# A change to a kernel

A Trainium2 kernel in raw Bass. Each change is traced through the code before it is run; then its result is given, and at the end why.

## The inputs

From the reference program:

~~~python
kernel_name = 'mk_adaln_ffn_d1_seqx_r2_20b41e'
_drawn_inputs = setup_inputs
def setup_inputs(seed: int=0):
    np.random.seed(seed)
    _w = jnp.asarray
    def _rec_inputs():
        import jax
        import jax.numpy as jnp
        _rk = jax.random.key(seed)
        x = -0.000125 + 0.9999 * jax.random.normal(jax.random.fold_in(_rk, 1), (128, 128, 1024), jnp.float32)
        _lenS = 128 - jax.random.randint(jax.random.fold_in(_rk, 7), (128,), 0, max(1, 128 // 4) + 1, jnp.int32)
        _lenS2 = 128 - jax.random.randint(jax.random.fold_in(_rk, 8), (128,), 0, max(1, 128 // 4) + 1, jnp.int32)
        itok_B_0_7 = jax.random.randint(jax.random.fold_in(_rk, 11), (128,), 0, 8, jnp.int32)
        fside_8xS_0 = -0.00162727 + 0.0609077 * jax.random.normal(jax.random.fold_in(_rk, 12), (8, 128), jnp.float32)
        return (x, itok_B_0_7, fside_8xS_0)
    x, itok_B_0_7, fside_8xS_0 = _rec_inputs()
    def _L0_cond_setup():
        import jax, jax.numpy as jnp
        import numpy as np
        B, C, T = (64, 128, 1024)
        D, N = (128, 8)
        key = jax.random.key(seed)
        k_x, k_s, k_w, k_b = jax.random.split(key, 4)
        scale = 1.0 / np.sqrt(C)
        x = jax.random.normal(k_x, (B, C, T), dtype=jnp.float32)
        subjects = jax.random.randint(k_s, (B,), 0, N, dtype=jnp.int64)
        weights = jax.random.normal(k_w, (N, C, D), dtype=jnp.float32) * scale
        bias = jax.random.normal(k_b, (N, D), dtype=jnp.float32) * scale
        return {'x': x, 'subjects': subjects, 'weights': weights, 'bias': bias}
    _L0_cond_all = _L0_cond_setup()
    _L0_cond_in = {k: v for k, v in _L0_cond_all.items() if k in ('weights',)}
    del _L0_cond_all
    def _L0_ffn_setup():
        import jax, jax.numpy as jnp
        import numpy as np
        D_IN = 1024
        D_OUT = 1024
        EPS = 1e-05
        key = jax.random.key(seed)
        k_x, k_w = jax.random.split(key)
        x = jax.random.normal(k_x, (8, 1024, D_IN), dtype=jnp.float32)
        weight = jax.random.normal(k_w, (D_OUT, D_IN), dtype=jnp.float32)
        gamma = jnp.ones((D_OUT,), dtype=jnp.float32)
        beta = jnp.zeros((D_OUT,), dtype=jnp.float32)
        ln_weight = jnp.ones((D_IN,), dtype=jnp.float32)
        ln_bias = jnp.zeros((D_IN,), dtype=jnp.float32)
        return {'x': x, 'weight': weight, 'gamma': gamma, 'beta': beta, 'ln_weight': ln_weight, 'ln_bias': ln_bias}
    _L0_ffn_all = _L0_ffn_setup()
    _L0_ffn_in = {k: v for k, v in _L0_ffn_all.items() if k in ('weight', 'gamma', 'beta', 'ln_weight', 'ln_bias')}
    del _L0_ffn_all
    return {'x': x, 'itok_B_0_7': itok_B_0_7, 'fside_8xS_0': fside_8xS_0, 'L0_cond_weights': _L0_cond_in['weights'], 'L0_ffn_weight': _L0_ffn_in['weight'], 'L0_ffn_gamma': _L0_ffn_in['gamma'], 'L0_ffn_beta': _L0_ffn_in['beta'], 'L0_ffn_ln_weight': _L0_ffn_in['ln_weight'], 'L0_ffn_ln_bias': _L0_ffn_in['ln_bias']}
def setup_inputs(seed=0):
    import zlib
    import numpy as np
    out = dict(_drawn_inputs(seed))
    spreads = {'L0_ffn_gamma': (1.0, 0.2),
     'L0_ffn_beta': (0.0, 0.1),
     'L0_ffn_ln_weight': (1.0, 0.2),
     'L0_ffn_ln_bias': (0.0, 0.1)}
    factors = {}
    for name, (base, spread) in spreads.items():
        noise = np.random.default_rng([zlib.crc32(name.encode()), seed]).standard_normal(out[name].shape)
        drawn = base * np.exp(spread * noise) if base else spread * noise
        out[name] = jnp.asarray(drawn.astype(out[name].dtype))
    for name, factor in factors.items():
        out[name] = (out[name] * factor).astype(out[name].dtype)
    return out
~~~

## The kernel

This version passes the check below.

~~~python
import math
from contextlib import ExitStack
import numpy as np
import concourse.bass as bass
from concourse import mybir
B, C, T = 128, 128, 1024
S = 8
P = 128
K = T // P
HALF = 512
Q = 32
NQ = P // Q
EPS = 1e-5
UNROLL = 4
LATE = 16
DOTS = 2
APART = 4
def adaln_ffn(nc, x, subject, bias, cond_w, weight, gamma, beta, ln_w, ln_b, out):
    f32, f32r, bf16 = mybir.dt.float32, mybir.dt.float32r, mybir.dt.bfloat16
    ACT, ALU, AX = mybir.ActivationFunctionType, mybir.AluOpType, mybir.AxisListType
    ctx = ExitStack()
    with ctx:
        def sb(name, shape, dt=f32):
            return ctx.enter_context(nc.sbuf_tensor(name, shape, dt))
        def ps(name, shape, dt=f32):
            return ctx.enter_context(nc.psum_tensor(name, shape, dt))
        def sem(name):
            return ctx.enter_context(nc.semaphore(name))
        signT = sb("signT", [P, K, T], f32r)
        subj_w = sb("subj_w", [P, S, C])
        bias_dev = sb("bias_dev", [P, S, C])
        out_gain = sb("out_gain", [P, T])
        out_shift = sb("out_shift", [P, T])
        lnw_t = sb("lnw_t", [P, K])
        w_max_pairs = sb("w_max_pairs", [P, K // 2])
        subj_id = sb("subj_id", [1, B], mybir.dt.int32)
        neg_half = sb("neg_half", [P, 1])
        ident = sb("ident", [P, P], bf16)
        w_max = sb("w_max", [P, K])
        w_max_row = sb("w_max_row", [P, 1])
        w_max_all = sb("w_max_all", [P, 1])
        w_rows = sb("w_rows", [P, K, T])
        w_sign = sb("w_sign", [P, K, T], bf16)
        xs = sb("xs", [P, UNROLL, T])
        xc = sb("xc", [P, 2, T])
        x_copy = sb("x_copy", [P, T])
        x_sum = sb("x_sum", [P, 2])
        x_mean_neg = sb("x_mean_neg", [P, 2])
        h = sb("h", [P, 2, T])
        hw = sb("hw", [P, 2, T])
        hi = sb("hi", [P, 2, T], f32r)
        lo = sb("lo", [P, 2, T], f32r)
        sq = sb("sq", [P, T])
        rstd = sb("rstd", [P, 2])
        scaled = sb("scaled", [P, T])
        ys = sb("ys", [P, 2, T])
        sq_turn = sb("sq_turn", [P, T // Q])
        sq_group = sb("sq_group", [P, NQ])
        sq_own = sb("sq_own", [P, NQ + 1])
        var_eps = sb("var_eps", [P, 1])
        w_max_wide = sb("w_max_wide", [P, Q])
        w_max_turn = sb("w_max_turn", [P, Q])
        lnb_dot = sb("lnb_dot", [P, Q])
        lnb_turn = sb("lnb_turn", [P, Q])
        lnb_row = w_rows[:, 0, :]
        lnb_signed = w_rows[:, 1, :]
        beta_row = w_rows[:, 2, :]
        w_max_rows = w_rows[:, 3, 0:P]
        bias_row = ys[0:1, 0, :]
        one_row = ys[0:1, 1, 0:P]
        w_max_dram = nc.dram_tensor("w_max_dram", (NQ, Q), f32).ap()
        lnb_dram = nc.dram_tensor("lnb_dram", (K, NQ, Q), f32).ap()
        sq_dram = nc.dram_tensor("sq_dram", (NQ, Q, NQ), f32).ap()
        big_ps = ps("big_ps", [P, 2, T])
        h_ps = ps("h_ps", [P, T])
        idle_in = sb("idle_in", [P, HALF], bf16)
        idle_ps = ps("idle_ps", [P, HALF])
        turn_ps = [big_ps[:, n // 2, (n % 2) * HALF:(n % 2 + 1) * HALF].bitcast(bf16)
                   .rearrange("p (k o) -> p k o", k=K) for n in range(4)]
        x_loaded = [sem(f"x_loaded{n}") for n in range(UNROLL)]
        y_stored = [sem(f"y_stored{n}") for n in range(2)]
        w_loaded = [sem(f"w_loaded{n}") for n in range(K)]
        subj_w_loaded = sem("subj_w_loaded")
        bias_loaded = sem("bias_loaded")
        lnw_loaded = sem("lnw_loaded")
        lnb_loaded = sem("lnb_loaded")
        subj_id_loaded = sem("subj_id_loaded")
        gamma_loaded = sem("gamma_loaded")
        beta_loaded = sem("beta_loaded")
        one_made = sem("one_made")
        idle_cleared = sem("idle_cleared")
        bias_spread = sem("bias_spread")
        const_made = sem("const_made")
        eps_made = sem("eps_made")
        signed = sem("signed")
        turned = sem("turned")
        kept = sem("kept")
        w_max_step = sem("w_max_step")
        w_max_put = sem("w_max_put")
        w_max_got = sem("w_max_got")
        w_max_done = sem("w_max_done")
        bias_step = sem("bias_step")
        gain_done = sem("gain_done")
        sums_cleared = sem("sums_cleared")
        lnb_step = sem("lnb_step")
        shift_step = sem("shift_step")
        lnb_put = sem("lnb_put")
        lnb_got = sem("lnb_got")
        late_shifted = sem("late_shifted")
        summed = sem("summed")
        mean_done = sem("mean_done")
        centred = sem("centred")
        projected = sem("projected")
        h_done = sem("h_done")
        squared = sem("squared")
        hw_done = sem("hw_done")
        hi_done = sem("hi_done")
        lo_done = sem("lo_done")
        sq_turned = sem("sq_turned")
        sq_grouped = sem("sq_grouped")
        sq_put = sem("sq_put")
        own_free = sem("own_free")
        sq_got = sem("sq_got")
        var_done = sem("var_done")
        rstd_done = sem("rstd_done")
        big_done = sem("big_done")
        big_read = sem("big_read")
        shifted = sem("shifted")
        y_done = sem("y_done")
        last_half_done = sem("last_half_done")
        last_half_scaled = sem("last_half_scaled")
        last_half_y_done = sem("last_half_y_done")
        block = ctx.enter_context(nc.Block())
        @block.sync
        def _(sp):
            def load(b, slot):
                sp.dma_start(xs[:, slot, :], x[bass.ds(b, 1), :, :].rearrange("b c t -> c (b t)"))\
                  .then_inc(x_loaded[slot], 16)
            def store(b, buf):
                sp.wait_ge(y_done, b + 1)
                sp.dma_start(out[bass.ds(b, 1), :, :].rearrange("b c t -> c (b t)"), ys[:, buf, :])\
                  .then_inc(y_stored[buf], 16)
            def regroup_squares(b, first=False):
                sp.wait_ge(sq_grouped, b + 1)
                sp.dma_start(sq_dram.rearrange("g d q -> (g d) q"), sq_group[:]).then_inc(sq_put, 16)
                if not first:
                    sp.wait_ge(var_done, b)
                    sp.sem_inc(own_free, 1)
                sp.wait_ge(sq_put, 16 * (b + 1))
                for q in range(NQ):
                    sp.dma_start(sq_own[q * Q:(q + 1) * Q, 0:NQ], sq_dram[:, :, q].rearrange("g d -> d g"),
                                 allow_slow_non_contiguous=True).then_inc(sq_got, 16)
            def load_weights(j):
                sp.dma_start(w_rows[:, j, :], weight[j * P:(j + 1) * P, :]).then_inc(w_loaded[j], 16)
            load_weights(0)
            load_weights(1)
            load(0, 0)
            sp.dma_start(subj_w[:], cond_w.rearrange("s c d -> c s d")).then_inc(subj_w_loaded, 16)
            for j in range(2, K):
                load_weights(j)
            load(1, 1)
            sp.dma_start(out_gain[:], gamma.partition_broadcast(P)).then_inc(gamma_loaded, 16)
            load(2, 2)
            load(3, 3)
            sp.wait_ge(w_max_step, 1)
            sp.wait_ge(signed, 1)
            sp.dma_start(lnb_row, ln_b.partition_broadcast(P)).then_inc(lnb_loaded, 16)
            sp.wait_ge(w_max_step, 3)
            sp.wait_ge(signed, 3)
            sp.dma_start(beta_row, beta.partition_broadcast(P)).then_inc(beta_loaded, 16)
            sp.wait_ge(eps_made, 1)
            regroup_squares(0, first=True)
            sp.wait_ge(w_max_step, K + 2)
            sp.dma_start(w_max_dram, w_max_turn[0:P:Q, :]).then_inc(w_max_put, 16)
            sp.wait_ge(w_max_put, 16)
            sp.wait_ge(signed, 4)
            sp.dma_start(w_max_rows, w_max_dram.rearrange("q d -> (q d)").partition_broadcast(P))\
              .then_inc(w_max_got, 16)
            sp.wait_ge(sq_got, 16 * NQ)
            regroup_squares(1)
            def turn_around(b, slot):
                store(b, slot % 2)
                load(b + UNROLL, slot)
                regroup_squares(b + 2)
            for b in range(LATE):
                turn_around(b, b % UNROLL)
                if b == DOTS + K - 2:
                    sp.wait_ge(lnb_step, K + 1)
                    for q in range(NQ):
                        sp.dma_start(lnb_dram[:, q, :], lnb_turn[q * Q:q * Q + K, :]).then_inc(lnb_put, 16)
                    sp.wait_ge(lnb_put, 16 * NQ)
                    sp.dma_start(out_shift[:], lnb_dram.rearrange("k q d -> (k q d)").partition_broadcast(P))\
                      .then_inc(lnb_got, 16)
            with sp.Fori(LATE // UNROLL, B // UNROLL - 1) as g:
                for u in range(UNROLL):
                    turn_around(UNROLL * g + u, u)
            for b in range(B - UNROLL, B - 1):
                store(b, b % 2)
                if b + 2 < B:
                    regroup_squares(b + 2)
            for n, o in enumerate((0, HALF)):
                sp.wait_ge(last_half_y_done, n + 1)
                sp.dma_start(out[B - 1, :, o:o + HALF], ys[:, 1, o:o + HALF]).then_inc(y_stored[1], 16)
            sp.wait_ge(y_stored[0], 16 * (B // 2))
            sp.wait_ge(y_stored[1], 16 * (B // 2 + 1))
        @block.scalar
        def _(act):
            act.dma_start(bias_row, bias.rearrange("(a s) d -> a (s d)", a=1)).then_inc(bias_loaded, 16)
            act.dma_start(subj_id[:], subject.rearrange("(a n) -> a n", a=1)).then_inc(subj_id_loaded, 16)
            act.dma_start(lnw_t[:], ln_w.rearrange("(k p) -> p k", p=P), allow_slow_non_contiguous=True)\
               .then_inc(lnw_loaded, 16)
            def centre(b, u, loads, steady):
                par = u % 2
                act.wait_ge(x_loaded[u % UNROLL], 16 * loads)
                nc.scalar.activation(x_copy[:], xs[:, u % UNROLL, :], ACT.Copy,
                                     accum_out=x_sum[:, par:par + 1]).then_inc(summed, 1)
                act.wait_ge(summed, b + 1)
                nc.scalar.activation(x_mean_neg[:, par:par + 1], x_sum[:, par:par + 1], ACT.Copy,
                                     scale=-1.0 / T).then_inc(mean_done, 1)
                act.wait_ge(mean_done, b + 1)
                if steady:
                    act.wait_ge(projected, b - 1)
                nc.scalar.activation(xc[:, par, :], xs[:, u % UNROLL, :], ACT.Identity,
                                     bias=x_mean_neg[:, par:par + 1]).then_inc(centred, 1)
            def high_part(b, par, steady):
                act.wait_ge(hw_done, b + 1)
                if steady:
                    act.wait_ge(big_done, b - 1)
                nc.scalar.activation(hi[:, par, :], hw[:, par, :], ACT.Copy).then_inc(hi_done, 1)
            def square(b, par, first=False):
                if not first:
                    act.wait_ge(sq_turned, b)
                nc.scalar.activation(sq[:], h[:, par, :], ACT.Square, scale=1.0 / math.sqrt(T))\
                  .then_inc(squared, 1)
            def scale_and_square(b, par, steady):
                act.wait_ge(h_done, b + 1)
                if steady:
                    act.wait_ge(lo_done, b - 1)
                for k in range(K):
                    last = nc.scalar.activation(hw[:, par, k * P:(k + 1) * P],
                                                h[:, par, k * P:(k + 1) * P],
                                                ACT.Copy, scale=lnw_t[:, k:k + 1])
                last.then_inc(hw_done, 1)
                high_part(b, par, steady)
                square(b, par)
            def sign(j):
                act.wait_ge(w_loaded[j], 16)
                nc.scalar.activation(w_sign[:, j, :], w_rows[:, j, :], ACT.Sign).then_inc(signed, 1)
            sign(0)
            sign(1)
            centre(0, 0, 1, False)
            for j in range(2, 6):
                sign(j)
            high_part(0, 0, False)
            sign(6)
            sign(7)
            centre(1, 1, 1, False)
            square(0, 0, first=True)
            def window(i, u, loads, steady):
                centre(i + 2, u + 2, loads + (u + 2) // UNROLL, steady or i + 2 >= 2)
                scale_and_square(i + 1, (u + 1) % 2, steady or i + 1 >= 2)
            for i in range(UNROLL):
                window(i, i, 1, False)
            with act.Fori(1, B // UNROLL - 1) as g:
                for u in range(UNROLL):
                    window(UNROLL * g + u, u, g + 1, True)
            for u in range(UNROLL):
                i = B - UNROLL + u
                if i + 2 < B:
                    centre(i + 2, u + 2, B // UNROLL, True)
                if i + 1 < B:
                    scale_and_square(i + 1, (u + 1) % 2, True)
        @block.tensor
        def _(pe):
            def project(b, par, first=False):
                s = pe.value_load(subj_id[0:1, bass.ds(b, 1)], min_val=0, max_val=S - 1)
                pe.wait_ge(centred, b + 1)
                if not first:
                    pe.wait_ge(h_done, b)
                for k in range(K):
                    last = nc.tensor.matmul(h_ps[:, k * P:(k + 1) * P], xc[:, par, k * P:(k + 1) * P],
                                            subj_w[:, bass.ds(s, 1), :].rearrange("c a d -> c (a d)"),
                                            start=True, stop=True)
                last.then_inc(projected, 1)
            def large_product(b, par, steady):
                pe.wait_ge(hi_done, b + 1)
                pe.wait_ge(lo_done, b + 1)
                if steady:
                    pe.wait_ge(big_read, b - 1)
                for k in range(K):
                    for part in (hi, lo):
                        for o in (0, HALF):
                            last = product_step(par, k, part, o)
                last.then_inc(big_done, 1)
            def first_large_product():
                pe.wait_ge(hi_done, 1)
                pe.wait_ge(lo_done, 1)
                for o in (0, HALF):
                    pe.wait_ge(kept, 5 if o == 0 else K)
                    for k in range(K):
                        for part in (hi, lo):
                            last = product_step(0, k, part, o)
                        if o == 0 and k == 3:
                            project(1, 1)
                last.then_inc(big_done, 1)
            def product_step(par, k, part, o):
                return nc.tensor.matmul(big_ps[:, par, o:o + HALF], part[:, par, k * P:(k + 1) * P],
                                        signT[:, k, o:o + HALF], start=(k == 0 and part is hi),
                                        stop=(k == K - 1 and part is lo))
            def last_large_product(b, par):
                pe.wait_ge(hi_done, b + 1)
                pe.wait_ge(lo_done, b + 1)
                pe.wait_ge(big_read, b - 1)
                for o in (0, HALF):
                    for k in range(K):
                        for part in (hi, lo):
                            last = product_step(par, k, part, o)
                    last.then_inc(last_half_done, 1)
            pe.wait_ge(const_made, 3)
            def turn(j):
                pe.wait_ge(signed, j + 1)
                if j >= 4:
                    pe.wait_ge(kept, j - 3)
                for k in range(K):
                    last = nc.tensor.transpose(turn_ps[j % 4][:, k, :], w_sign[:, j, k * P:(k + 1) * P],
                                               ident[:])
                last.then_inc(turned, 1)
            def keep_busy(steps):
                for n in range(steps):
                    nc.tensor.matmul(idle_ps[:], ident[:], idle_in[:], start=True, stop=True)
            pe.wait_ge(idle_cleared, 1)
            pe.wait_ge(one_made, 1)
            pe.wait_ge(bias_loaded, 16)
            for o in (0, HALF):
                last = nc.tensor.matmul(h_ps[:, o:o + HALF], one_row, bias_row[:, o:o + HALF],
                                        start=True, stop=True)
            last.then_inc(bias_spread, 1)
            turn(0)
            keep_busy(2)
            turn(1)
            keep_busy(8)
            pe.wait_ge(bias_step, 2)
            pe.wait_ge(subj_id_loaded, 16)
            pe.wait_ge(subj_w_loaded, 16)
            project(0, 0, first=True)
            for j in range(2, K):
                turn(j)
                keep_busy(3 if j < K - 1 else 6)
            first_large_product()
            def window(i, u, steady):
                project(i + 1, (u + 1) % 2)
                large_product(i, u % 2, steady)
            for i in range(1, UNROLL):
                window(i, i, i >= 2)
            with pe.Fori(1, B // UNROLL - 1) as g:
                for u in range(UNROLL):
                    window(UNROLL * g + u, u, True)
            for u in range(UNROLL):
                i = B - UNROLL + u
                if i + 1 < B:
                    project(i + 1, (u + 1) % 2)
                if i + 1 < B:
                    large_product(i, u % 2, True)
                else:
                    last_large_product(i, u % 2)
        @block.vector
        def _(dve):
            def scale_product(b, u):
                par = u % 2
                dve.wait_ge(big_done, b + 1)
                dve.wait_ge(rstd_done, b + 1)
                nc.vector.scalar_tensor_tensor(scaled[:], big_ps[:, par, :], rstd[:, par:par + 1],
                                               out_gain[:], ALU.mult, ALU.mult).then_inc(big_read, 1)
            def add_x(b, u, stores, late):
                dve.wait_ge(big_read, b + 1)
                if late:
                    dve.wait_ge(shifted, b - (LATE - 1))
                if stores is not None:
                    dve.wait_ge(y_stored[u % 2], 16 * stores)
                nc.vector.tensor_tensor(ys[:, u % 2, :], scaled[:], xs[:, u % UNROLL, :], ALU.add)\
                  .then_inc(y_done, 1)
            def take_h(b, u, steady):
                par = u % 2
                s = dve.value_load(subj_id[0:1, bass.ds(b, 1)], min_val=0, max_val=S - 1)
                dve.wait_ge(projected, b + 1)
                if steady:
                    dve.wait_ge(squared, b - 1)
                    dve.wait_ge(hw_done, b - 1)
                nc.vector.tensor_tensor(h[:, par, :].rearrange("p (k d) -> p k d", k=K),
                                        h_ps[:].rearrange("p (k d) -> p k d", k=K),
                                        bias_dev[:, bass.ds(s, 1), :].broadcast_to([P, K, C]),
                                        ALU.add).then_inc(h_done, 1)
            def shift_x(b, u):
                dve.wait_ge(centred, b + 1)
                nc.vector.tensor_tensor(xs[:, u % UNROLL, :], xs[:, u % UNROLL, :], out_shift[:],
                                        ALU.add).then_inc(shifted, 1)
            def low_part(b, par, steady):
                dve.wait_ge(hi_done, b + 1)
                if steady:
                    dve.wait_ge(big_done, b - 1)
                else:
                    dve.wait_ge(lo_done, b)
                nc.vector.tensor_tensor(lo[:, par, :], hw[:, par, :], hi[:, par, :].bitcast(f32),
                                        ALU.subtract).then_inc(lo_done, 1)
            def sum_partitions(b, first=False):
                dve.wait_ge(squared, b + 1)
                nc.vector.tensor_reduce(sq_turn[:], sq[:].rearrange("p (n d) -> p n d", d=Q),
                                        AX.X, ALU.add, apply_transpose=True).then_inc(sq_turned, 1)
                dve.wait_ge(sq_turned, b + 1)
                if not first:
                    dve.wait_ge(sq_put, 16 * b)
                nc.vector.tensor_reduce(sq_group[:], sq_turn[:].rearrange("p (k q) -> p q k", k=K),
                                        AX.X, ALU.add).then_inc(sq_grouped, 1)
            def variance(b, first=False):
                dve.wait_ge(sq_got, 16 * NQ * (b + 1))
                if not first:
                    dve.wait_ge(rstd_done, b)
                nc.vector.tensor_reduce(var_eps[:], sq_own[:], AX.X, ALU.add).then_inc(var_done, 1)
            def keep(j):
                dve.wait_ge(turned, j + 1)
                nc.vector.tensor_copy(signT[:, :, j * P:(j + 1) * P], turn_ps[j % 4])\
                  .then_inc(kept, 1)
            def block_max(j):
                dve.wait_ge(w_loaded[j], 16)
                nc.vector.tensor_reduce(w_max[:, j:j + 1], w_rows[:, j, :], AX.X, ALU.max,
                                        apply_absolute_value=True).then_inc(w_max_step, 1)
            nc.vector.memset(idle_in[:], 0.0).then_inc(idle_cleared, 1)
            nc.vector.memset(one_row, 1.0).then_inc(one_made, 1)
            nc.vector.memset(lnb_dot[:], 0.0).then_inc(sums_cleared, 1)
            nc.vector.memset(w_max_wide[:], 0.0).then_inc(sums_cleared, 1)
            block_max(0)
            dve.wait_ge(bias_spread, 1)
            nc.vector.tensor_scalar(h[:, 1, :], h_ps[:], float(T), 1.0 / T, ALU.mult, ALU.mult)\
              .then_inc(bias_step, 1)
            dve.wait_ge(bias_step, 1)
            nc.vector.tensor_tensor(bias_dev[:].rearrange("p s d -> p (s d)"), h_ps[:], h[:, 1, :],
                                    ALU.subtract).then_inc(bias_step, 1)
            dve.wait_ge(bias_step, 2)
            keep(0)
            keep(1)
            block_max(1)
            dve.wait_ge(subj_id_loaded, 16)
            take_h(0, 0, False)
            for j in range(2, K):
                keep(j)
            block_max(2)
            sum_partitions(0, first=True)
            take_h(1, 1, False)
            block_max(3)
            block_max(4)
            block_max(5)
            low_part(1, 1, False)
            block_max(6)
            take_h(2, 2, True)
            block_max(7)
            dve.wait_ge(w_max_step, K)
            dve.wait_ge(sums_cleared, 2)
            nc.vector.tensor_reduce(w_max_wide[:, 0:1], w_max[:], AX.X, ALU.max).then_inc(w_max_step, 1)
            dve.wait_ge(w_max_step, K + 1)
            nc.vector.transpose(w_max_turn[:], w_max_wide[:]).then_inc(w_max_step, 1)
            def make_gain():
                dve.wait_ge(w_max_got, 16)
                nc.vector.tensor_reduce(w_max_all[:], w_max_rows, AX.X, ALU.max).then_inc(w_max_done, 1)
                dve.wait_ge(gamma_loaded, 16)
                dve.wait_ge(w_max_done, 1)
                nc.vector.tensor_scalar(out_gain[:], out_gain[:], w_max_all[:, 0:1], None, ALU.mult)\
                  .then_inc(gain_done, 1)
                dve.wait_ge(gain_done, 1)
            def dot_with_lnb(j):
                dve.wait_ge(signed, K)
                dve.wait_ge(lnb_loaded, 16)
                dve.wait_ge(sums_cleared, 1)
                if j:
                    dve.wait_ge(lnb_step, j)
                nc.vector.scalar_tensor_tensor(lnb_signed, w_sign[:, j, :], 1.0, lnb_row,
                                               ALU.mult, ALU.mult, accum_out=lnb_dot[:, j:j + 1])\
                  .then_inc(lnb_step, 1)
            def turn_dots():
                dve.wait_ge(lnb_step, K)
                nc.vector.transpose(lnb_turn[:], lnb_dot[:]).then_inc(lnb_step, 1)
            def scale_shift():
                dve.wait_ge(lnb_got, 16)
                nc.vector.tensor_tensor(out_shift[:], out_shift[:], out_gain[:], ALU.mult)\
                  .then_inc(shift_step, 1)
            def finish_shift():
                dve.wait_ge(shift_step, 1)
                dve.wait_ge(beta_loaded, 16)
                nc.vector.tensor_tensor(out_shift[:], out_shift[:], beta_row, ALU.add)\
                  .then_inc(shift_step, 1)
                dve.wait_ge(shift_step, 2)
            sum_partitions(1)
            variance(0, first=True)
            make_gain()
            low_part(2, 0, True)
            scale_product(0, 0)
            add_x(0, 0, None, False)
            variance(1)
            sum_partitions(2)
            def window(i, u, stores, late, between):
                scale_product(i - 1, u - 1)
                take_h(i + 1, u + 1, True)
                add_x(i - 1, u - 1, stores, late)
                between(i + 1, u + 1)
                variance(i)
                low_part(i + 1, (u + 1) % 2, True)
                sum_partitions(i + 1)
            def early_work(b, u):
                i = b - 1
                if i < DOTS + K:
                    dot_with_lnb(i - DOTS)
                elif i == DOTS + K + 1:
                    scale_shift()
                elif i == DOTS + K + 2:
                    finish_shift()
                elif b >= LATE:
                    shift_x(b, u)
            for i in range(2, LATE + 1):
                window(i, i, (i - 1) // 2 if i >= 3 else None, False, early_work)
                if i == DOTS + K - 1:
                    turn_dots()
            with dve.Fori(LATE // UNROLL, B // UNROLL - 1) as g:
                for u in range(1, UNROLL + 1):
                    window(UNROLL * g + u, u, (UNROLL // 2) * g + (u - 1) // 2, True, shift_x)
            for i in range(B - UNROLL + 1, B):
                scale_product(i - 1, i - 1)
                if i + 1 < B:
                    take_h(i + 1, i + 1, True)
                add_x(i - 1, i - 1, (i - 1) // 2, True)
                variance(i)
                if i + 1 < B:
                    shift_x(i + 1, i + 1)
                    low_part(i + 1, (i + 1) % 2, True)
                    sum_partitions(i + 1)
            dve.wait_ge(rstd_done, B)
            dve.wait_ge(shifted, B - LATE)
            dve.wait_ge(y_stored[1], 16 * (B // 2 - 1))
            for n, o in enumerate((0, HALF)):
                cols = slice(o, o + HALF)
                dve.wait_ge(last_half_done, n + 1)
                nc.vector.scalar_tensor_tensor(scaled[:, cols], big_ps[:, 1, cols], rstd[:, 1:2],
                                               out_gain[:, cols], ALU.mult, ALU.mult)\
                  .then_inc(last_half_scaled, 1)
                dve.wait_ge(last_half_scaled, n + 1)
                nc.vector.tensor_tensor(ys[:, 1, cols], scaled[:, cols], xs[:, UNROLL - 1, cols],
                                        ALU.add).then_inc(last_half_y_done, 1)
        @block.gpsimd
        def _(pool):
            nc.gpsimd.memset(neg_half[:], -0.5).then_inc(const_made, 1)
            nc.gpsimd.memset(ident[:], 0.0).then_inc(const_made, 1)
            pool.wait_ge(const_made, 2)
            nc.gpsimd.affine_select(out=ident[:], in_=ident[:], compare_op=ALU.not_equal, fill=1.0,
                                    base=0, pattern=[[-1, P]], channel_multiplier=1)\
              .then_inc(const_made, 1)
            nc.gpsimd.memset(sq_own[:, NQ:], EPS).then_inc(eps_made, 1)
            pool.wait_ge(lnw_loaded, 16)
            pool.wait_ge(h_done, 1)
            nc.gpsimd.tensor_tensor(hw[:, 0, :].rearrange("p (k d) -> p k d", k=K),
                                    h[:, 0, :].rearrange("p (k d) -> p k d", k=K),
                                    lnw_t[:].rearrange("p (k a) -> p k a", a=1).broadcast_to([P, K, P]),
                                    ALU.mult).then_inc(hw_done, 1)
            pool.wait_ge(hi_done, 1)
            pool.wait_ge(hw_done, 1)
            nc.gpsimd.tensor_tensor(lo[:, 0, :], hw[:, 0, :], hi[:, 0, :].bitcast(f32), ALU.subtract)\
              .then_inc(lo_done, 1)
            def inverse_deviation(b, par, steady):
                pool.wait_ge(var_done, b + 1)
                if steady:
                    pool.wait_ge(big_read, b - 1)
                nc.gpsimd.tensor_tensor(rstd[:, par:par + 1], var_eps[:], neg_half[:],
                                        ALU.pow).then_inc(rstd_done, 1)
            def shift_late(b):
                pool.wait_ge(shift_step, 2)
                pool.wait_ge(y_stored[b % 2], 16 * (b // 2 + 1))
                pool.dma_start(out[b, :, :], out_shift[:], accum_op=ALU.add).then_inc(late_shifted, 16)
            for b in range(B):
                inverse_deviation(b, b % 2, b >= 2)
                n, rest = divmod(b - (LATE + 3), APART)
                if rest == 0 and 0 <= n < LATE:
                    shift_late(n)
            pool.wait_ge(late_shifted, 16 * LATE)
_INS = ["x", "itok_B_0_7", "fside_8xS_0", "L0_cond_weights", "L0_ffn_weight", "L0_ffn_gamma",
        "L0_ffn_beta", "L0_ffn_ln_weight", "L0_ffn_ln_bias"]
def kernel(**inputs):
    import concourse.bacc as bacc
    from concourse.bass_utils import run_bass_kernel_spmd
    nc = bacc.Bacc("TRN2", target_bir_lowering=False, num_devices=1)
    arrays, aps = {}, []
    for name in _INS:
        a = np.ascontiguousarray(inputs[name])
        arrays[f"in_{name}"] = a
        aps.append(nc.dram_tensor(f"in_{name}", a.shape, mybir.dt.from_np(a.dtype),
                                  kind="ExternalInput").ap())
    aps.append(nc.dram_tensor("out_0", (B, C, T), mybir.dt.float32, kind="ExternalOutput").ap())
    adaln_ffn(nc, *aps)
    result = run_bass_kernel_spmd(nc, [arrays], core_ids=[0])
    return result.results[0]["out_0"]
~~~

## The check

Each version is built for the chip and then run in the instruction-level simulator with its race detector on. The run must end, and the outputs must be finite and agree with the reference within bounds. A version can fail by a data race, a semaphore race, a deadlock, NaN or inf, wrong values, a read of memory that it has not written, or a refusal by the build. The simulator fills memory that was never written with NaN and refuses most reads of bytes that still belong to an earlier tile.

## Change 1, to the kernel above

~~~diff
--- before.py
+++ after.py
@@ -11,7 +11,10 @@
 Q = 32
 NQ = P // Q
 EPS = 1e-5
-UNROLL = 4
+UNROLL = 8
+PE_UNROLL = 4
+FIRST_SLOTS = 4
+LAST_PARTS = ((0, 512), (512, 256), (768, 256))
 LATE = 16
 DOTS = 2
 APART = 4
@@ -41,7 +44,7 @@
         w_max_all = sb("w_max_all", [P, 1])
         w_rows = sb("w_rows", [P, K, T])
         w_sign = sb("w_sign", [P, K, T], bf16)
-        xs = sb("xs", [P, UNROLL, T])
+        first_xs = sb("first_xs", [P, FIRST_SLOTS, T])
         xc = sb("xc", [P, 2, T])
         x_copy = sb("x_copy", [P, T])
         x_sum = sb("x_sum", [P, 2])
@@ -67,6 +70,9 @@
         beta_row = w_rows[:, 2, :]
         w_max_rows = w_rows[:, 3, 0:P]
         bias_row = ys[0:1, 0, :]
+        def xs(u):
+            n = u % UNROLL
+            return first_xs[:, n, :] if n < FIRST_SLOTS else w_rows[:, n, :]
         one_row = ys[0:1, 1, 0:P]
         w_max_dram = nc.dram_tensor("w_max_dram", (NQ, Q), f32).ap()
         lnb_dram = nc.dram_tensor("lnb_dram", (K, NQ, Q), f32).ap()
@@ -127,14 +133,14 @@
         big_read = sem("big_read")
         shifted = sem("shifted")
         y_done = sem("y_done")
-        last_half_done = sem("last_half_done")
-        last_half_scaled = sem("last_half_scaled")
-        last_half_y_done = sem("last_half_y_done")
+        last_part_done = sem("last_part_done")
+        last_part_scaled = sem("last_part_scaled")
+        last_part_y_done = sem("last_part_y_done")
         block = ctx.enter_context(nc.Block())
         @block.sync
         def _(sp):
             def load(b, slot):
-                sp.dma_start(xs[:, slot, :], x[bass.ds(b, 1), :, :].rearrange("b c t -> c (b t)"))\
+                sp.dma_start(xs(slot), x[bass.ds(b, 1), :, :].rearrange("b c t -> c (b t)"))\
                   .then_inc(x_loaded[slot], 16)
             def store(b, buf):
                 sp.wait_ge(y_done, b + 1)
@@ -168,16 +174,20 @@
             sp.wait_ge(w_max_step, 3)
             sp.wait_ge(signed, 3)
             sp.dma_start(beta_row, beta.partition_broadcast(P)).then_inc(beta_loaded, 16)
-            sp.wait_ge(eps_made, 1)
-            regroup_squares(0, first=True)
             sp.wait_ge(w_max_step, K + 2)
             sp.dma_start(w_max_dram, w_max_turn[0:P:Q, :]).then_inc(w_max_put, 16)
             sp.wait_ge(w_max_put, 16)
-            sp.wait_ge(signed, 4)
+            sp.wait_ge(signed, K)
             sp.dma_start(w_max_rows, w_max_dram.rearrange("q d -> (q d)").partition_broadcast(P))\
               .then_inc(w_max_got, 16)
+            load(4, 4)
+            sp.wait_ge(eps_made, 1)
+            regroup_squares(0, first=True)
+            load(5, 5)
             sp.wait_ge(sq_got, 16 * NQ)
             regroup_squares(1)
+            load(6, 6)
+            load(7, 7)
             def turn_around(b, slot):
                 store(b, slot % 2)
                 load(b + UNROLL, slot)
@@ -198,11 +208,11 @@
                 store(b, b % 2)
                 if b + 2 < B:
                     regroup_squares(b + 2)
-            for n, o in enumerate((0, HALF)):
-                sp.wait_ge(last_half_y_done, n + 1)
-                sp.dma_start(out[B - 1, :, o:o + HALF], ys[:, 1, o:o + HALF]).then_inc(y_stored[1], 16)
+            for n, (o, width) in enumerate(LAST_PARTS):
+                sp.wait_ge(last_part_y_done, n + 1)
+                sp.dma_start(out[B - 1, :, o:o + width], ys[:, 1, o:o + width]).then_inc(y_stored[1], 16)
             sp.wait_ge(y_stored[0], 16 * (B // 2))
-            sp.wait_ge(y_stored[1], 16 * (B // 2 + 1))
+            sp.wait_ge(y_stored[1], 16 * (B // 2 - 1 + len(LAST_PARTS)))
         @block.scalar
         def _(act):
             act.dma_start(bias_row, bias.rearrange("(a s) d -> a (s d)", a=1)).then_inc(bias_loaded, 16)
@@ -212,7 +222,7 @@
             def centre(b, u, loads, steady):
                 par = u % 2
                 act.wait_ge(x_loaded[u % UNROLL], 16 * loads)
-                nc.scalar.activation(x_copy[:], xs[:, u % UNROLL, :], ACT.Copy,
+                nc.scalar.activation(x_copy[:], xs(u), ACT.Copy,
                                      accum_out=x_sum[:, par:par + 1]).then_inc(summed, 1)
                 act.wait_ge(summed, b + 1)
                 nc.scalar.activation(x_mean_neg[:, par:par + 1], x_sum[:, par:par + 1], ACT.Copy,
@@ -220,7 +230,7 @@
                 act.wait_ge(mean_done, b + 1)
                 if steady:
                     act.wait_ge(projected, b - 1)
-                nc.scalar.activation(xc[:, par, :], xs[:, u % UNROLL, :], ACT.Identity,
+                nc.scalar.activation(xc[:, par, :], xs(u), ACT.Identity,
                                      bias=x_mean_neg[:, par:par + 1]).then_inc(centred, 1)
             def high_part(b, par, steady):
                 act.wait_ge(hw_done, b + 1)
@@ -242,7 +252,8 @@
                                                 ACT.Copy, scale=lnw_t[:, k:k + 1])
                 last.then_inc(hw_done, 1)
                 high_part(b, par, steady)
-                square(b, par)
+                if steady:
+                    square(b, par)
             def sign(j):
                 act.wait_ge(w_loaded[j], 16)
                 nc.scalar.activation(w_sign[:, j, :], w_rows[:, j, :], ACT.Sign).then_inc(signed, 1)
@@ -257,10 +268,15 @@
             centre(1, 1, 1, False)
             square(0, 0, first=True)
             def window(i, u, loads, steady):
-                centre(i + 2, u + 2, loads + (u + 2) // UNROLL, steady or i + 2 >= 2)
-                scale_and_square(i + 1, (u + 1) % 2, steady or i + 1 >= 2)
-            for i in range(UNROLL):
-                window(i, i, 1, False)
+                centre(i + 2, u + 2, loads + (u + 2) // UNROLL, steady)
+                scale_and_square(i + 1, (u + 1) % 2, steady)
+            centre(2, 2, 1, True)
+            scale_and_square(1, 1, False)
+            centre(3, 3, 1, True)
+            square(1, 1)
+            scale_and_square(2, 0, True)
+            for i in range(2, UNROLL):
+                window(i, i, 1, True)
             with act.Fori(1, B // UNROLL - 1) as g:
                 for u in range(UNROLL):
                     window(UNROLL * g + u, u, g + 1, True)
@@ -303,19 +319,19 @@
                         if o == 0 and k == 3:
                             project(1, 1)
                 last.then_inc(big_done, 1)
-            def product_step(par, k, part, o):
-                return nc.tensor.matmul(big_ps[:, par, o:o + HALF], part[:, par, k * P:(k + 1) * P],
-                                        signT[:, k, o:o + HALF], start=(k == 0 and part is hi),
+            def product_step(par, k, part, o, width=HALF):
+                return nc.tensor.matmul(big_ps[:, par, o:o + width], part[:, par, k * P:(k + 1) * P],
+                                        signT[:, k, o:o + width], start=(k == 0 and part is hi),
                                         stop=(k == K - 1 and part is lo))
             def last_large_product(b, par):
                 pe.wait_ge(hi_done, b + 1)
                 pe.wait_ge(lo_done, b + 1)
                 pe.wait_ge(big_read, b - 1)
-                for o in (0, HALF):
+                for o, width in LAST_PARTS:
                     for k in range(K):
                         for part in (hi, lo):
-                            last = product_step(par, k, part, o)
-                    last.then_inc(last_half_done, 1)
+                            last = product_step(par, k, part, o, width)
+                    last.then_inc(last_part_done, 1)
             pe.wait_ge(const_made, 3)
             def turn(j):
                 pe.wait_ge(signed, j + 1)
@@ -345,18 +361,18 @@
             project(0, 0, first=True)
             for j in range(2, K):
                 turn(j)
-                keep_busy(3 if j < K - 1 else 6)
+                keep_busy(3 if j < K - 1 else 0)
             first_large_product()
             def window(i, u, steady):
                 project(i + 1, (u + 1) % 2)
                 large_product(i, u % 2, steady)
-            for i in range(1, UNROLL):
+            for i in range(1, PE_UNROLL):
                 window(i, i, i >= 2)
-            with pe.Fori(1, B // UNROLL - 1) as g:
-                for u in range(UNROLL):
-                    window(UNROLL * g + u, u, True)
-            for u in range(UNROLL):
-                i = B - UNROLL + u
+            with pe.Fori(1, B // PE_UNROLL - 1) as g:
+                for u in range(PE_UNROLL):
+                    window(PE_UNROLL * g + u, u, True)
+            for u in range(PE_UNROLL):
+                i = B - PE_UNROLL + u
                 if i + 1 < B:
                     project(i + 1, (u + 1) % 2)
                 if i + 1 < B:
@@ -377,7 +393,7 @@
                     dve.wait_ge(shifted, b - (LATE - 1))
                 if stores is not None:
                     dve.wait_ge(y_stored[u % 2], 16 * stores)
-                nc.vector.tensor_tensor(ys[:, u % 2, :], scaled[:], xs[:, u % UNROLL, :], ALU.add)\
+                nc.vector.tensor_tensor(ys[:, u % 2, :], scaled[:], xs(u), ALU.add)\
                   .then_inc(y_done, 1)
             def take_h(b, u, steady):
                 par = u % 2
@@ -392,7 +408,7 @@
                                         ALU.add).then_inc(h_done, 1)
             def shift_x(b, u):
                 dve.wait_ge(centred, b + 1)
-                nc.vector.tensor_tensor(xs[:, u % UNROLL, :], xs[:, u % UNROLL, :], out_shift[:],
+                nc.vector.tensor_tensor(xs(u), xs(u), out_shift[:],
                                         ALU.add).then_inc(shifted, 1)
             def low_part(b, par, steady):
                 dve.wait_ge(hi_done, b + 1)
@@ -444,14 +460,12 @@
             for j in range(2, K):
                 keep(j)
             block_max(2)
-            sum_partitions(0, first=True)
+            block_max(3)
             take_h(1, 1, False)
-            block_max(3)
             block_max(4)
             block_max(5)
+            block_max(6)
             low_part(1, 1, False)
-            block_max(6)
-            take_h(2, 2, True)
             block_max(7)
             dve.wait_ge(w_max_step, K)
             dve.wait_ge(sums_cleared, 2)
@@ -488,9 +502,12 @@
                 nc.vector.tensor_tensor(out_shift[:], out_shift[:], beta_row, ALU.add)\
                   .then_inc(shift_step, 1)
                 dve.wait_ge(shift_step, 2)
+            sum_partitions(0, first=True)
+            take_h(2, 2, True)
+            dve.wait_ge(sq_grouped, 1)
             sum_partitions(1)
+            make_gain()
             variance(0, first=True)
-            make_gain()
             low_part(2, 0, True)
             scale_product(0, 0)
             add_x(0, 0, None, False)
@@ -534,15 +551,15 @@
             dve.wait_ge(rstd_done, B)
             dve.wait_ge(shifted, B - LATE)
             dve.wait_ge(y_stored[1], 16 * (B // 2 - 1))
-            for n, o in enumerate((0, HALF)):
-                cols = slice(o, o + HALF)
-                dve.wait_ge(last_half_done, n + 1)
+            for n, (o, width) in enumerate(LAST_PARTS):
+                cols = slice(o, o + width)
+                dve.wait_ge(last_part_done, n + 1)
                 nc.vector.scalar_tensor_tensor(scaled[:, cols], big_ps[:, 1, cols], rstd[:, 1:2],
                                                out_gain[:, cols], ALU.mult, ALU.mult)\
-                  .then_inc(last_half_scaled, 1)
-                dve.wait_ge(last_half_scaled, n + 1)
-                nc.vector.tensor_tensor(ys[:, 1, cols], scaled[:, cols], xs[:, UNROLL - 1, cols],
-                                        ALU.add).then_inc(last_half_y_done, 1)
+                  .then_inc(last_part_scaled, 1)
+                dve.wait_ge(last_part_scaled, n + 1)
+                nc.vector.tensor_tensor(ys[:, 1, cols], scaled[:, cols], xs(B - 1)[:, cols],
+                                        ALU.add).then_inc(last_part_y_done, 1)
         @block.gpsimd
         def _(pool):
             nc.gpsimd.memset(neg_half[:], -0.5).then_inc(const_made, 1)
~~~

### Trace

1. The diff, hunk by hunk.
- Constants: `UNROLL` 8, `PE_UNROLL` 4, `FIRST_SLOTS` 4, `LAST_PARTS` widths 512/256/256.
- `xs` buffer becomes `first_xs` (4 slots); `xs(u)` maps slots 4..7 to `w_rows[:, 4..7, :]`.
- Semaphores `last_half_*` become `last_part_*`.
- SP: `regroup_squares(0)` moves after the w_max exchange; `signed` wait 4 becomes K; loads 4..7 are added; three last stores, final `y_stored[1]` target changed.
- ACT: `xs(u)` reads; `square(1,1)` delayed past `centre(3)`; explicit prologue.
- PE: `product_step` takes a width; `last_large_product` has three parts; loops use `PE_UNROLL`; last `keep_busy` is 0.
- DVE: `block_max`, `take_h(2)`, `sum_partitions(0)`, `make_gain` reordered; `sq_grouped` wait added; three-part tail.

2. Do the weights still live when x lands on them? `load(4, 4)` writes `w_rows[:, 4, :]`. Readers of rows 4..7 are `sign(j)` and `block_max(j)`. SP first passes `sp.wait_ge(w_max_step, K + 2)`, which needs all eight block maxima, and `sp.wait_ge(signed, K)`, all eight signs. Loads 5, 6, 7 follow on the same queue after those waits. The rows used as `lnb_row`, `lnb_signed`, `beta_row`, `w_max_rows` are 0, 1, 2, 3, disjoint from 4..7. Closed by the `signed, K` wait. SBUF size is unchanged, since `first_xs` has four slots as before.

3. Slot reuse. `turn_around(b, b % 8)` waits `y_done >= b+1` before loading b+8 into the slot. b=0 loads 8 into slot 0, after `add_x(0)` has read it; `add_x` also depends on centre through projection. SP covers b=0..15, then g=2..14 gives b=16..119, so the last load is 127. The tail is 120..126. ACT load counts: window(6) has centre(8) with 1+8//8=2; g=14,u=7 has centre(121), 15+1=16, the sixteenth load of slot 1. The tail uses 16. Correct.

4. ACT prologue: is a batch skipped or doubled? Centre runs 0,1,2,3, then `window(2)`..`window(7)` gives 4..9, and the loop 10..121, then 122..127. Scale runs 1,2,3..8, then 9..120, then 121..127. Squares: 0, then 1 explicitly (the `steady` False call omits it), then 2 onward. `square(1,1)` waits `sq_turned >= 1` before writing `sq`. Complete.

5. Deadlock question around the new DVE order. `take_h(1)` needs `projected` 2. PE issues `project(1,1)` after `kept` 5, and DVE issues all keeps earlier. `low_part(1)` needs `hi_done` 2; ACT gives it after `centre(2)` (`projected` 1) and `h_done` 2. DVE then finishes the w_max transpose, freeing SP. `sum_partitions(0)` needs `squared` 1. `take_h(2)` needs `projected` 3, which needs `centred` 3 and `h_done` 2: available once `first_large_product` ends. `sum_partitions(1)` needs `squared` 2: ACT needs `centre(3)` (`projected` 2) and `sq_turned` 1: available. It also needs `sq_put` 16, from SP's `regroup_squares(0)`, which needs `sq_grouped` 1. SP then waits `sq_got` 64, then `sq_grouped` 2, then `var_done` 1; DVE reaches `variance(0)` after `make_gain`, whose `w_max_got` was issued earlier by SP. No cycle.

6. Is `sq_turn` overwritten early? The second reduce of `sum_partitions(0)` reads it and increments `sq_grouped`; the added `dve.wait_ge(sq_grouped, 1)` stands before the next writer. `sq_own` is refilled only after `var_done`. `take_h(2)` overwrites `h` slot 0 after `squared >= 1` and `hw_done >= 1`; ACT's own first `hw_done` increment comes after its `high_part(0)` waited for the pool's, so the value is unambiguous.

7. DVE loops. Static windows are i=2..16; g=2..14 with u=1..8 gives i=17..120; the tail is 121..127. The stores argument is 4g+(u-1)//2 = (i-1)//2, e.g. i=17 gives 8: batch 16 needs the eight even batches 0..14 stored. Parities agree. `shift_x(16)` and `shift_x(17)` come from `early_work` at i=15 and 16; `add_x(16)` at i=17 waits `shifted >= 1`. Correct.

8. PE loops: 1..3, then g=1..30 gives 4..123, then 124..127. Batch 127 has par 1. `keep_busy(0)` issues nothing and nothing waits for its matmuls. Final store count: batches 1..125 give 63 stores, plus 3, equal to B//2-1+3 = 66. Batch 127 reads `xs(127)`, slot 7, loaded by b=119.

9. The three-part tail against PSUM banks. One batch of `big_ps` is 1024 fp32 per partition, two 2 KiB banks. For par 1, columns 0:512 fill one bank and 512:1024 the next. So part 1 (512:768) and part 2 (768:1024) share a bank and all four quadrants. The halves before the change were exactly one bank each.

10. Does the second `start` damage part 1? Part 2's first matmul has start=True and clears the written-bits of the whole bank, not its data. Part 1's sixteen matmuls are issued and complete before it, in order, so nothing accumulates later onto cleared bits. Values are sound.

11. Is DVE kept off the bank while PE writes it? PE issues `last.then_inc(last_part_done, 1)` after part 1 and goes straight on to part 2 with no wait. DVE runs `dve.wait_ge(last_part_done, n + 1)` with n=1, i.e. 2, then reads `big_ps[:, 1, 512:768]` in `scalar_tensor_tensor`. Nothing orders this read with part 2's sixteen matmuls into 768:1024. The Trainium skill's PSUM page says a TensorE write and a VectorE read of one bank and quadrant at the same time collide, even on disjoint columns, and that the guard must go by bank.

12. Can they actually overlap? Part 2 is 16 matmuls of 256 columns, at least about 107 ns each warm, so roughly 1.7 µs. DVE's part-0 work, two 512-element operations of about 0.7 µs each, fits within part 1's similar time, so the part-1 read starts near the beginning of part 2. The overlap is expected on a normal schedule.

13. Do other bank pairs stay apart? Part 0 is read while parts 1 and 2 write the other bank: clean. In `first_large_product`, `kept` 5 for the first bank and K for the second order the transposed copies by bank. Steady windows use alternate `par`, ordered by `big_read`. Only the tail breaks the pattern.

14. Weighing. The aliased slots, prologue, counts and reordered waits all close. The one fault is at the end: an unordered PE write and DVE read in the same bank and quadrants. The bytes are disjoint, so a detector that compares only bytes would let it by; one that follows the bank rule reports it. The forecast is a PSUM bank conflict at batch 127.

Verdict before the run: it fails with a data race (chance of passing: 36 in 100).

### Result

The version failed with a data race.

~~~text
PsumBankConflict: PSUM bank conflict (core 0): DVE READ(big_ps) and the earlier PE WRITE(big_ps) both use PSUM bank 3, partitions 0-31, and nothing orders them: the earlier instruction is PE instruction #5227 and engine DVE is only synchronized with PE instructions through #5211.
Prior Instruction I-2042 :  PE Matmult out=[dt.float32@big_ps_set+1792:[[2048, 128], [1, 256]]] in=[dt.float32r@signT_set+7936:[[8192, 128], [1, 256]], dt.float32r@lo_set+1920:[[2048, 128], [1, 128]]] start_tensor_calc=False stop_tensor_calc=True tile_size=(128, 128) tile_position=(0, 0)  update:S[last_part_done]++1
Current Instruction I-3461 : DVE TensorScalarPtr wait:S[last_part_done]>=2 out=[dt.float32@scaled_set+512:[[1024, 128], [1, 256]]] in=[dt.float32@big_ps_set+1536:[[2048, 128], [1, 256]], dt.float32@rstd_set+1:[[2, 128], [1, 1]], dt.float32@out_gain_set+512:[[1024, 128], [1, 256]]] op0=AluOpType.mult reverse0=False op1=AluOpType.mult reverse1=False apply_transpose=False is_tensor_scalar_addr=False is_scalar_tensor_tensor=True is_tensor_tensor_scan=False negate_second_output=False  update:S[last_part_scaled]++1
~~~

## Trying a fix

Step 11 found this. PE #5227, writing `big_ps` from offset 1792 and raising `last_part_done`, closes the third part; DVE's read at 1536, after `last_part_done` >= 2, is ordered only through #5211. Giving the third part the unread `idle_ps` bank keeps all three parts overlapping.

~~~diff
--- before.py
+++ after.py
@@ -74,4 +74,6 @@
             n = u % UNROLL
             return first_xs[:, n, :] if n < FIRST_SLOTS else w_rows[:, n, :]
+        def last_ps(o, width):
+            return big_ps[:, 1, o:o + width] if o <= HALF else idle_ps[:, 0:width]
         one_row = ys[0:1, 1, 0:P]
         w_max_dram = nc.dram_tensor("w_max_dram", (NQ, Q), f32).ap()
@@ -320,6 +322,8 @@
                             project(1, 1)
                 last.then_inc(big_done, 1)
-            def product_step(par, k, part, o, width=HALF):
-                return nc.tensor.matmul(big_ps[:, par, o:o + width], part[:, par, k * P:(k + 1) * P],
+            def product_step(par, k, part, o, width=HALF, into=None):
+                if into is None:
+                    into = big_ps[:, par, o:o + width]
+                return nc.tensor.matmul(into, part[:, par, k * P:(k + 1) * P],
                                         signT[:, k, o:o + width], start=(k == 0 and part is hi),
                                         stop=(k == K - 1 and part is lo))
@@ -331,5 +335,5 @@
                     for k in range(K):
                         for part in (hi, lo):
-                            last = product_step(par, k, part, o, width)
+                            last = product_step(par, k, part, o, width, last_ps(o, width))
                     last.then_inc(last_part_done, 1)
             pe.wait_ge(const_made, 3)
@@ -555,5 +559,5 @@
                 cols = slice(o, o + width)
                 dve.wait_ge(last_part_done, n + 1)
-                nc.vector.scalar_tensor_tensor(scaled[:, cols], big_ps[:, 1, cols], rstd[:, 1:2],
+                nc.vector.scalar_tensor_tensor(scaled[:, cols], last_ps(o, width), rstd[:, 1:2],
                                                out_gain[:, cols], ALU.mult, ALU.mult)\
                   .then_inc(last_part_scaled, 1)
~~~

The three parts now write three different banks, so each DVE read follows the `last_part_done` count of its own bank's only remaining writer. `idle_ps` exists already and earlier held only PE's `keep_busy` output, which nothing reads; the first matmul with `start=True` overwrites it. Counts and space stay the same. The remaining risk is a later fault in the final operations or the value comparison, which the stop at the tail may have hidden. Chance of passing: 90 in 100.

The patched version passed the check.

The run confirms that the conflict on bank 3 is gone and that the outputs agree; the patched version was not run on a chip. The patch cures the fault: the third part's writes leave that bank, and both the matmul and the read follow through `last_ps`. It adds no wait and gives up neither the three parts nor a planned overlap. No other tail part shares a bank with a later one.

## Why change 1 failed

The rule is the one that step 11 takes from the Trainium skill's PSUM page: two engines on one bank and quadrant must be ordered, even where their bytes differ. Before the change each half filled one bank. The first half's read met writes only in the other bank, and the second half's read waited for all the matmuls.

A run on a chip would suffer if the accesses overlap: the page reports the collision error and that a colliding reader mostly gets wrong data. That overlap is likely by the timing in step 12; it was not measured.

The trace in hindsight. The forecast of a data race was right. Steps 9 and 11 decided it, and both hold. The result settles step 14's doubt whether the detector follows the bank rule or only bytes: it follows banks. The patched version keeps the same reordered prologue, aliased slots and counts, and the check found no fault in what steps 2 to 8 cover. Step 12's overlap is a timing estimate, not run.

To carry over. When two engines may use PSUM at the same time, for instance VectorE reading one part of a product while TensorE writes the next, check that the two accesses lie in different 2 KiB banks (512 fp32 columns) or in different 32-partition quadrants, or that a wait orders them. Separate columns are not enough.
